# A change to a kernel

A Trainium2 kernel in raw Bass. Each change is traced through the code before it is run; then its result is given, and at the end why.

## The inputs

The reference program's inputs, by name, type and shape:

~~~text
x: float32 [1250, 768]
src: int32 [20000]
dst: int32 [20000]
edge_type_3: int32 [20000]
L0_gnn_W: float32 [768, 768]
L0_gnn_b: float32 [768]
L1_gnn_W1: float32 [3, 768, 768]
L1_gnn_q1: float32 [768, 4]
L1_gnn_k1: float32 [768, 4]
L1_gnn_b1: float32 [768]
L1_gnn_W2: float32 [3, 768, 768]
L1_gnn_q2: float32 [768, 1]
L1_gnn_k2: float32 [768, 1]
L1_gnn_b2: float32 [768]
~~~

## The kernel

This version passes the check below. Parts that the changes do not touch are left out, as marked.

~~~python
from contextlib import ExitStack
import concourse.bass as bass
from concourse import mybir
ALU = mybir.AluOpType
ACT = mybir.ActivationFunctionType
AX = mybir.AxisListType
F32 = mybir.dt.float32
BF16 = mybir.dt.bfloat16
F16 = mybir.dt.float16
I32 = mybir.dt.int32
ds = bass.ds
P = 128
N = 1250
E = 20000
D = 768
R = 3
NT = (N + P - 1) // P
NP_ = NT * P
KT = D // P
LAST = N - (NT - 1) * P
EP, EC = 125, 160
assert EP * EC == E
PAIR = 2 * P
MAXPAIRS = (E + NT * (PAIR - 1)) // PAIR
PAIRS_STEP = 3
NPAIR = R * NT * PAIRS_STEP
KB = 2 * PAIRS_STEP
SPREAD = 4
SPREAD_BANK = 2
MAX_AT = (1, 3, 5, 7, 8, 9)
MAX_STEPS = (R - 1) * len(MAX_AT)
SQ, SM = 32, 8
assert MAX_STEPS >= NT and len(MAX_AT) % 2 == 0
assert NPAIR >= MAXPAIRS + 2
T = 2 * NPAIR
HALF = D // 2
RING = 3
ROW = D + 4
GROUPS_W = {3: 2, 7: 2, 11: 1, 14: 1}
GROUPS_P = (2, 2, 2, 2, 1, 1, 1, 1, 1, 1)
ROUND = 12582912.0
NEG = -1.5e38
EPS_LN = 1e-5
EPS_Z = 1e-16
SLOPE = 0.2
def gnn_kernel(nc, x, src, dst, edge_type, W0, b0, W1, q1, k1, b1, W2, q2, k2, b2, out, debug=None):
    HEADS = {1: 4, 2: 1}
    Wd = {1: W1, 2: W2}
    qd = {1: q1, 2: q2}
    kd = {1: k1, 2: k2}
    bd = {0: b0, 1: b1, 2: b2}
    WIDTH = {0: D + 1, 1: D + HEADS[1], 2: D + HEADS[2]}
    rows = {l: nc.dram_tensor(f"rows{l}", [NP_ if l == 0 else R * NP_, WIDTH[l]], F32).ap() for l in (0, 1, 2)}
    keys = {l: nc.dram_tensor(f"keys{l}", [R * NP_, HEADS[l]], F32).ap() for l in (1, 2)}
    with ExitStack() as ctx:
        def sb(name, shape, dt=F32):
            return ctx.enter_context(nc.sbuf_tensor(name, shape, dt))
        def sem(name):
            return ctx.enter_context(nc.semaphore(name))
        ps = ctx.enter_context(nc.psum_tensor("ps", [P, 8, 512], F32))
        psf = ps[:, :, :].rearrange("p b c -> p (b c)")
        xs = sb("xs", [P, NT, D])
        hT = sb("hT", [P, KT, NP_])
        wreg = sb("wreg", [P, 2, KT, D])
        hw0 = wreg[:, :, :, :].rearrange("p a k d -> p (a k d)")[:, 0:NT * D].rearrange("p (t d) -> p t d", t=NT)
# ... lines 66 to 69 left out
        hn = sb("hn", [P, 2, D])
        stage = sb("stage", [P, 2, ROW])
        zw = sb("zw", [P, 2, 2, 4, P])
        negm = hn[:, 0, 0:4 * P].rearrange("p (a b c) -> p a b c", a=2, b=2)
        s16 = sb("s16", [P, 2, P], BF16)
        bias = sb("bias", [P, D])
        etmp = sb("etmp", [P, D])
# ... lines 77 to 79 left out
        def temp(words, dt=F32, parts=P):
            v = stf[0:parts, at[0]:at[0] + words]
            at[0] += words
            assert at[0] <= T * P // 2
            return v if dt == F32 else v.bitcast(dt)
# ... lines 85 to 101 left out
        PB = 8
# ... lines 103 to 107 left out
        iota_f = sb("iota_f", [P, T])
# ... lines 109 to 114 left out
        wqk = {l: sb(f"wqk{l}", [P, KT, 2, R * HEADS[l]]) for l in (1, 2)}
        qk1 = sb("qk1", [P, KT, 2, HEADS[1]])
        qkb = zw[:, :, :, :, :].rearrange("p a b h c -> p (a b h c)")[:, 0:2 * D].rearrange("p (a d) -> p a d", a=2)
        al = sb("al", [P, T * 4])
        fields = al[:, 0:2 * T].rearrange("p (f c) -> p f c", f=2)
        t_r = al[:, 2 * T:3 * T]
        t_s = al[:, 3 * T:4 * T]
        tl = sb("tl", [P, T])
        idx0 = sb("idx0", [P, T], I32)
        idxr = sb("idxr", [P, T + KB], I32)
        idxs = sb("idxs", [P, 2 * RING], I32)
        kidx = sb("kidx", [P, 2, 2 * PAIRS_STEP], I32)
        rmask = sb("rmask", [P, T, R])
        tot = sb("tot", [P, NT])
        cnt = sb("cnt", [P, NT])
        pstart = sb("pstart", [P, 2, NT + 6])
        base = sb("base", [P, NT])
        bounds = sb("bounds", [P, NT + 1], I32)
        deg = sb("deg", [P, NT])
        dinv = sb("dinv", [P, NT])
        stats = sb("stats", [P, 2, 6])
        mv = sb("mv", [P, NT, 2])
        vare = sb("vare", [P, NT])
        rstd = sb("rstd", [P, NT])
        kst = sb("kst", [P, R, NT, 4])
        q16 = sb("q16", [P, NT, 3, R * 4], BF16)
        m16 = sb("m16", [P, NT, 3, 4], BF16)
        mx = sb("mx", [P, NT, 4])
        mxr = sb("mxr", [P, NT, 4])
        kb = sb("kb", [P, 2, 2 * PAIRS_STEP, 4])
        qs = sb("qs", [P, T * 4])
        me = qs
        atmp = sb("atmp", [P, KB * 4])
        btmp = sb("btmp", [P, KB * 4])
        ctmp = sb("ctmp", [P, KB * 4])
        z = sb("z", [P, 4])
        rz = sb("rz", [P, 4])
        qe = ringf[:, 0:T * R * 4]
        s_x = [sem(f"s_x{i}") for i in range(4)]
        s_edges = sem("s_edges")
        s_w0 = sem("s_w0")
        s_qk = sem("s_qk")
        s_qkb = sem("s_qkb")
# ... lines 158 to 162 left out
        s_bias = [sem(f"s_bias{i}") for i in range(3)]
# ... lines 164 to 167 left out
        t_ready, t_free = sem("t_ready"), sem("t_free")
# ... lines 169 to 175 left out
        deg_ready, dinv_ready = sem("deg_ready"), sem("dinv_ready")
        hn_ready = sem("hn_ready")
        p_ready = sem("p_ready")
        hw_ready = sem("hw_ready")
# ... lines 180 to 183 left out
        w_in = {l: sem(f"w_in{l}") for l in (0, 1, 2)}
        w_used = {l: sem(f"w_used{l}") for l in (0, 1, 2)}
# ... lines 186 to 189 left out
        acc_free = {l: sem(f"acc_free{l}") for l in (0, 1, 2)}
        x1_ready = sem("x1_ready")
# ... lines 192 to 203 left out
        k_used = {l: sem(f"k_used{l}") for l in (1, 2)}
        k_ix = sem("k_ix")
        al_step = {l: sem(f"al_step{l}") for l in (1, 2)}
        nm_step = {l: sem(f"nm_step{l}") for l in (1, 2)}
        b_used = {l: sem(f"b_used{l}") for l in (1, 2)}
        m_chain = {l: sem(f"m_chain{l}") for l in (1, 2)}
        z_in = {l: sem(f"z_in{l}") for l in (1, 2)}
        z_done = {l: sem(f"z_done{l}") for l in (1, 2)}
        z_read = {l: sem(f"z_read{l}") for l in (1, 2)}
        m16_ready = sem("m16_ready")
        me_done = {l: sem(f"me_done{l}") for l in (1, 2)}
        al_ready, e_ready = sem("al_ready"), sem("e_ready")
        elu_in, elu_exp = sem("elu_in"), sem("elu_exp")
        rows_go = {l: sem(f"rows_go{l}") for l in (1, 2)}
        o_ready = sem("o_ready")
        s_out = sem("s_out")
        s_dbg = sem("s_dbg")
        NW = R * KT
        tbank = [2 * (n % 2) for n in range(NW + NT)] + [4 + 2 * (n % 2) for n in range(2 * NT)]
        def tbuf(n):
            return psf[:, tbank[n] * 512:tbank[n] * 512 + D]
        def load_bounds(eng):
            eng.wait_ge(bounds_ready, 1)
            return [0] + [eng.value_load(bounds[0:1, j:j + 1], min_val=j, max_val=MAXPAIRS) for j in range(1, NT + 1)]
        locals_ = dict(locals())
        block = ctx.enter_context(nc.Block())
        @block.sync
        def _(sp):
# ... lines 232 to 236 left out
            sp.wait_ge(xpad, 1)
            sp.dma_start(xs[0:LAST, NT - 1, :], x[(NT - 1) * P:N, :]).then_inc(s_x[3], 16)
            for a, v in enumerate((qd[1], kd[1])):
                with nc.allow_non_contiguous_dma(reason="small vectors"):
                    sp.dma_start(qk1[:, :, a, :], v.rearrange("(t p) h -> p t h", p=P)).then_inc(s_qk, 16)
            def prepare_load(l, r, buf):
                sp.dma_start(wreg[:, buf, :, :], Wd[l][r].rearrange("(k p) n -> p k n", p=P)).then_inc(wprep_in[buf], 16)
            prepare_load(1, 0, 0)
            prepare_load(1, 1, 1)
            for a, v in enumerate((qd[2], kd[2])):
                sp.dma_start(qkb[:, a, :], v.rearrange("d o -> (d o)").partition_broadcast(P)).then_inc(s_qkb, 16)
            sp.dma_start(bias[:, :], bd[0].partition_broadcast(P)).then_inc(s_bias[0], 16)
            sp.wait_ge(wt_used, KT)
            prepare_load(1, 2, 0)
# ... lines 251 to 256 left out
            for nt in range(NT):
                sp.wait_ge(hw_ready, 2 * nt + 2)
                sp.dma_start(rows[0][nt * P:(nt + 1) * P, 0:D], hw0[:, nt, :]).then_inc(s_rows0, 16)
            sp.wait_ge(dinv_ready, 1)
            with nc.allow_non_contiguous_dma(reason="one column"):
                sp.dma_start(rows[0].rearrange("(t p) d -> p t d", p=P)[:, :, D:D + 1], dinv[:, :].unsqueeze(2)).then_inc(s_rows0, 16)
            bnd = load_bounds(sp)
            groups = (bnd[NT] + (RING - 1)) // RING
            def relay(l):
                sp.sem_inc(g_in[l], 1)
                with sp.Fori(0, groups) as g:
                    for s in range(2 * RING):
                        sp.wait_ge(g_sem[l][s], 16 * (g + 1))
                        sp.sem_inc(g_in[l], 1)
            relay(0)
            def load_weights(l, r):
                sp.dma_start(wreg[:, r % 2, :, :], Wd[l][r].rearrange("(k p) n -> p k n", p=P)).then_inc(s_wb[l][r % 2], 16)
            sp.wait_ge(x1_ready, NT)
            sp.dma_start(bias[:, :], bd[1].partition_broadcast(P)).then_inc(s_bias[1], 16)
            for l in (1, 2):
                if l == 1:
# ... lines 278 to 302 left out
                if l == 1:
                    sp.wait_ge(hn_ready, 3 * NT)
                    sp.dma_start(bias[:, :], bd[2].partition_broadcast(P)).then_inc(s_bias[2], 16)
            for j in range(NT):
                n = P if j < NT - 1 else LAST
                sp.wait_ge(o_ready, j + 1)
                sp.dma_start(out[j * P:j * P + n, :], xs[0:n, j, :]).then_inc(s_out, 16)
            sp.wait_ge(s_out, 16 * NT)
            if debug:
# ... lines 312 to 316 left out
        def _(pool):
            nc.gpsimd.iota(iota_f[:, :], [[1, T]], base=0, channel_multiplier=0, allow_small_or_imprecise_dtypes=True).then_inc(pool_c, 1)
            nc.gpsimd.iota(iota_h[:, :], [[1, T]], base=0, channel_multiplier=0, allow_small_or_imprecise_dtypes=True).then_inc(pool_c, 1)
            nc.gpsimd.iota(iota_p[:, :], [[0, 1]], base=0, channel_multiplier=1, allow_small_or_imprecise_dtypes=True).then_inc(pool_c, 1)
# ... lines 321 to 338 left out
            pool.wait_ge(deg_ready, 1)
            nc.gpsimd.tensor_tensor(dinv[:, :], deg[:, :], half[:, :], ALU.pow).then_inc(dinv_ready, 1)
            bnd = load_bounds(pool)
            groups = (bnd[NT] + (RING - 1)) // RING
            def gather_rows(l, idx, ix0):
                with pool.Fori(0, groups) as g:
                    pool.wait_ge(g_in[l], 2 * RING * g + 1)
                    nc.gpsimd.tensor_copy(idxs[:, :], idx[:, ds(g * (2 * RING), 2 * RING)]).then_inc(ix, 1)
                    pool.wait_ge(ix, g + (ix0 + 1))
                    pool.sem_inc(turn, 1)
                    for s in range(2 * RING):
                        if s % 2 == 0:
                            pool.wait_ge(w_used[l], g * (2 * RING) + (s + 2))
                            pool.sem_inc(turn, 1)
                        nc.gpsimd.indirect_dma_start(ring[:, s, 0:WIDTH[l]], None, rows[l], bass.IndirectOffsetOnAxis(idxs[:, s:s + 1], 0)).then_inc(g_sem[l][s], 16)
# ... lines 354 to 360 left out
            for l in (1, 2):
                H = HEADS[l]
                batches2 = (bnd[NT] + (2 * PAIRS_STEP - 1)) // (2 * PAIRS_STEP)
                def ask_keys(hf, batch, n):
                    nc.gpsimd.tensor_copy(kidx[:, hf, :], idxr[:, ds(batch * KB, KB)]).then_inc(k_ix, 1)
                    pool.wait_ge(k_ix, n)
                    pool.sem_inc(turn, 1)
                    for s in range(KB):
                        nc.gpsimd.indirect_dma_start(kb[:, hf, s, 0:H], None, keys[l], bass.IndirectOffsetOnAxis(kidx[:, hf, s:s + 1], 0)).then_inc(k_in[l][hf], 16)
                def score(hf, g):
                    batch = 2 * g + hf
                    pool.wait_ge(k_in[l][hf], 16 * KB * g + 16 * KB)
                    nc.gpsimd.tensor_tensor(atmp[:, 0:KB * H].rearrange("p (c h) -> p c h", h=H), qs[:, ds(batch * (KB * H), KB * H)].rearrange("p (c h) -> p c h", h=H), kb[:, hf, :, 0:H], ALU.add).then_inc(k_used[l], 1)
                    pool.wait_ge(k_used[l], batch + 1)
                    pool.sem_inc(turn, 1)
                    nc.gpsimd.tensor_scalar(btmp[:, 0:KB * H], atmp[:, 0:KB * H], 0.0, SLOPE, ALU.min, ALU.mult).then_inc(b_used[l], 1)
                    nc.gpsimd.tensor_scalar(ctmp[:, 0:KB * H], atmp[:, 0:KB * H], 0.0, None, ALU.max).then_inc(b_used[l], 1)
                    pool.wait_ge(b_used[l], 2 * batch + 2)
                    nc.gpsimd.tensor_tensor(al[:, ds(batch * (KB * H), KB * H)], btmp[:, 0:KB * H], ctmp[:, 0:KB * H], ALU.add).then_inc(al_step[l], PAIRS_STEP)
                    pool.wait_ge(al_step[l], PAIRS_STEP * batch + PAIRS_STEP)
                pool.wait_ge(s_keys, 16 * R * l)
# ... lines 382 to 397 left out
        def _(act):
            def copy_t(n, out_ap, func=ACT.Copy):
                act.wait_ge(t_ready, n + 1)
                return nc.scalar.activation(out_ap, tbuf(n), func)
            for n in range(NW):
                if n >= 2:
                    act.wait_ge(wt_used, n - 1)
                copy_t(n, wt[n % 2]).then_inc(t_free, 1)
            act.wait_ge(wt_used, NW)
            nc.scalar.activation(wqk[1][:, :, :, :], ps[:, 4, 0:KT * 2 * R * HEADS[1]].rearrange("p (k a q) -> p k a q", k=KT, a=2), ACT.Copy).then_inc(wq_copied, 1)
            for nt in range(NT):
                n = NW + nt
                copy_t(n, hT[:, :, nt * P:(nt + 1) * P], ACT.Relu).then_inc(t_free, 1)
                if nt >= 1:
                    for h in range(2):
                        act.wait_ge(p_ready, 2 * (nt - 1) + h + 1)
                        nc.scalar.activation(hw0[:, nt - 1, h * HALF:(h + 1) * HALF], ps[:, 4 + h, 0:HALF], ACT.Copy).then_inc(hw_ready, 1)
            for h in range(2):
                act.wait_ge(p_ready, 2 * (NT - 1) + h + 1)
                nc.scalar.activation(hw0[:, NT - 1, h * HALF:(h + 1) * HALF], ps[:, 4 + h, 0:HALF], ACT.Copy).then_inc(hw_ready, 1)
            bnd = load_bounds(act)
            act.wait_ge(perm_in, EC)
            for k in range(2 * (SPREAD - 1)):
                nc.scalar.activation(stT[:, ds(bnd[NT] * PAIR + k * P, P)], zero16[:, 0:P], ACT.Copy).then_inc(st_tail, 1)
            with act.Fori(0, bnd[NT]) as i:
                act.wait_ge(st_ready, i + 2)
                nc.scalar.activation(stT[:, ds(i * PAIR, PAIR)], ps[:, ds(i % 2 + 6, 1), 0:P].bitcast(BF16), ACT.Copy).then_inc(st_copied, 1)
            for l in (1, 2):
                H = HEADS[l]
                if l == 1:
                    for nt in range(NT):
                        copy_t(NW + NT + nt, hT[:, :, nt * P:(nt + 1) * P], ACT.Relu).then_inc(t_free, 1)
                for r in range(R):
                    for nt in range(NT):
                        b = nt % 2
                        if r * NT + nt >= 2:
                            act.wait_ge(stage_out[l][b], r * (16 * NT // 2) + 16 * (nt // 2))
                        for h in range(2):
                            act.wait_ge(p_ready, r * (2 * NT) + (2 * NT * (1 + R * (l - 1)) + 2 * nt + h + 1))
                            if H == 4:
                                o = stage[:, b, h * 2 * (HALF // 2 + 1):(h + 1) * 2 * (HALF // 2 + 1)].rearrange("p (a c) -> p a c", a=2)[:, :, 0:HALF // 2]
                                i_ = ps[:, 2 * b + h, 0:HALF].rearrange("p (a c) -> p a c", a=2)
                            else:
                                o = stage[:, b, h * HALF:(h + 1) * HALF]
                                i_ = ps[:, 2 * b + h, 0:HALF]
                            nc.scalar.activation(o, i_, ACT.Copy).then_inc(stage_in[l], 1)
                act.wait_ge(al_ready, l)
                nc.scalar.activation(al[:, 0:T * H], me[:, 0:T * H], ACT.Exp).then_inc(e_ready, 1)
                if l == 1:
                    for j in range(NT):
                        act.wait_ge(elu_in, j + 1)
                        nc.scalar.activation(etmp[:, :], etmp[:, :], ACT.Exp).then_inc(elu_exp, 1)
                        if j >= 1:
                            copy_t(NW + 2 * NT + j - 1, hT[:, :, (j - 1) * P:j * P]).then_inc(t_free, 1)
                    copy_t(NW + 3 * NT - 1, hT[:, :, (NT - 1) * P:NT * P]).then_inc(t_free, 1)
        @block.vector
        def _(dve):
            chain = [0]
            def link(ins):
                chain[0] += 1
                ins.then_inc(dve_c, 1)
                dve.wait_ge(dve_c, chain[0])
            V = nc.vector
            V.memset(xs[96:P, NT - 1, :], 0.0).then_inc(xpad, 1)
            dve.wait_ge(pool_c, 7)
            V.tensor_scalar(ident[:, :], iota_f[:, 0:P], iota_p[:, 0:1], None, ALU.is_equal).then_inc(consts, 1)
            V.tensor_scalar(ident16[:, :], iota_f[:, 0:P], iota_p[:, 0:1], None, ALU.is_equal).then_inc(consts, 1)
            V.tensor_scalar(upper[:, :], iota_f[0:EP, 0:P], iota_p[0:EP, 0:1], None, ALU.is_gt).then_inc(consts, 1)
            dve.wait_ge(s_edges, 48)
            link(V.tensor_copy(e_f, e_i))
# ... lines 468 to 506 left out
            def moments(j):
                V.bn_stats(stats[:, 0, :], xs[:, j, 0:HALF])
                link(V.bn_stats(stats[:, 1, :], xs[:, j, HALF:D]))
                link(V.bn_aggr(mv[:, j, :], stats[:, :, :].rearrange("p a c -> p (a c)")))
# ... lines 511 to 518 left out
            def edge_groups(first, count):
                with dve.Fori(first, first + count) as g:
                    for b in range(PB):
                        c = ds(g * PB + b, 1)
                        dve.wait_ge(perm_free, g * PB + (b + 1))
                        V.tensor_scalar(oh_lo[:, b, :], iota_h[0:EP, 0:P], slot_lo[:, c], None, ALU.is_equal)
                        V.tensor_scalar(oh_hi[:, b, 0, :], iota_h[0:EP, :], slot_hi[:, c], field1[:, c], ALU.is_equal, ALU.mult)
                        V.tensor_scalar(oh_hi[:, b, 1, :], iota_h[0:EP, :], slot_hi[:, c], field2[:, c], ALU.is_equal, ALU.mult).then_inc(perm_in, 1)
            def prepare(r):
                dve.wait_ge(wprep_in[1], 16 * (2 + r))
                if r == 0:
                    dve.wait_ge(s_qkb, 32)
                for k in range(KT):
                    for a in range(2):
                        n = (r * KT + k) * 2 + a
                        if n >= 2:
                            dve.wait_ge(ttr, n - 1)
                        V.tensor_tensor_reduce(stage[:, a, 0:D], wreg[:, 1, k, :], qkb[:, a, :], 1.0, 0.0, ALU.mult, ALU.add, wqk[2][:, k, a, r:r + 1]).then_inc(ttr, 1)
                dve.wait_ge(ttr, 2 * KT * (r + 1))
                dve.sem_inc(wq2_done, 1)
            sorted_ = sum(GROUPS_W.values())
            edge_groups(0, sorted_)
            for j in range(NT):
                if j >= 2:
                    dve.wait_ge(t_ready, NW + j - 1)
                V.tensor_scalar(hn[:, j % 2, :], xs[:, j, :], mv[:, j, 0:1], rstd[:, j:j + 1], ALU.subtract, ALU.mult).then_inc(hn_ready, 1)
                edge_groups(sorted_, GROUPS_P[j])
                sorted_ += GROUPS_P[j]
# ... lines 547 to 555 left out
            link(V.tensor_scalar(t_r[:, :], t_r[:, :], ROUND, None, ALU.add))
            link(V.tensor_scalar(t_r[:, :], t_r[:, :], -ROUND, 0.0, ALU.add, ALU.max))
            link(V.scalar_tensor_tensor(tl[:, :], t_r[:, :], -float(P), fields[:, 1, :], ALU.mult, ALU.add))
            link(V.tensor_scalar(tl[:, :], tl[:, :], -1.0, None, ALU.add))
            for r in range(R):
                V.tensor_scalar(rmask[:, :, r], t_r[:, :], float(r), None, ALU.is_equal)
            link(V.scalar_tensor_tensor(t_s[:, :], t_r[:, :], float(NP_), t_s[:, :], ALU.mult, ALU.add))
            V.tensor_copy(idxr[:, 0:T], t_s[:, :]).then_inc(slots_ready, 1)
            dve.wait_ge(slots_ready, 1)
            bnd = load_bounds(dve)
            groups = (bnd[NT] + (RING - 1)) // RING
            batches2 = (bnd[NT] + (2 * PAIRS_STEP - 1)) // (2 * PAIRS_STEP)
            def finish0(j):
                dve.wait_ge(w_used[0], 2 * bnd[j + 1] + 2 * RING)
                if j == 0:
                    dve.wait_ge(dinv_ready, 1)
                    dve.wait_ge(s_bias[0], 16)
                bk = 2 * (j % 2)
                link(V.scalar_tensor_tensor(etmp[:, :].rearrange("p (a c) -> p a c", a=2), hw0[:, j, :].rearrange("p (a c) -> p a c", a=2), dinv[:, j:j + 1], ps[:, bk:bk + 2, 0:HALF], ALU.mult, ALU.add))
                dve.sem_inc(acc_free[0], 1)
                link(V.scalar_tensor_tensor(xs[:, j, :], etmp[:, :], dinv[:, j:j + 1], xs[:, j, :], ALU.mult, ALU.add))
                V.tensor_tensor(xs[:, j, :], xs[:, j, :], bias[:, :], ALU.add).then_inc(x1_ready, 1)
                dve.wait_ge(x1_ready, j + 1)
                moments(j)
            for j in range(NT):
                with dve.Fori(bnd[j], bnd[j + 1]) as i:
                    for b in range(2):
                        t = 2 * i + b
                        if b == 0:
                            dve.wait_ge(st_ready, i + 1)
                        V.tensor_scalar(s16[:, b, :], iota_h[:, 0:P], tl[:, ds(t, 1)], None, ALU.is_equal).then_inc(o16_in, 1)
                        dve.wait_ge(g_in[0], t + 2)
                        dve.wait_ge(w_used[0], t + (2 * RING - 1))
                        V.tensor_scalar(zw[:, 0, b, 0, :], iota_f[:, 0:P], tl[:, ds(t, 1)], ring[:, ds((i % RING) * 2 + b, 1), D:D + 1].rearrange("p a c -> p (a c)"), ALU.is_equal, ALU.mult).then_inc(w_in[0], 1)
                if j >= 1:
                    finish0(j - 1)
            finish0(NT - 1)
            V.tensor_scalar(vare[:, :], mv[:, :, 1], EPS_LN, None, ALU.add).then_inc(var_ready, 1)
            def spread_banks(width, stride):
                per = 512 // stride
                for a in range(-(-NPAIR // per)):
                    n = min(per, NPAIR - a * per)
                    c = (SPREAD_BANK + a) * 512
                    v = psf[:, c:c + n * stride].rearrange("p (i x) -> p i x", x=stride)[:, :, 0:2 * width]
                    yield 2 * a * per, 2 * n, v
            for l in (1, 2):
                H = HEADS[l]
                if l == 1:
                    dve.wait_ge(rstd_ready, 2)
                    for j in range(NT):
                        dve.wait_ge(t_ready, NW + NT + j - 1)
                        V.tensor_scalar(hn[:, j % 2, :], xs[:, j, :], mv[:, j, 0:1], rstd[:, j:j + 1], ALU.subtract, ALU.mult).then_inc(hn_ready, 1)
                if l == 2:
                    dve.wait_ge(s_keys, 16 * R)
# ... lines 610 to 619 left out
                dve.sem_inc(q16_ready, 1)
                dve.wait_ge(g_in[l - 1], 2 * RING * groups + 1)
                dve.wait_ge(qe_done[l], 1)
                for t0, n, v in spread_banks(R * H, SQ):
                    for b in range(2):
                        last = V.tensor_tensor(qe[:, 0:T * R * H].rearrange("p (i b r h) -> p b i r h", b=2, r=R, h=H)[:, b, t0 // 2:(t0 + n) // 2],
                                               v.rearrange("p i (b r h) -> p b i r h", b=2, r=R)[:, b],
                                               rmask[:, :, :].rearrange("p (i b) r -> p b i r", b=2)[:, b, t0 // 2:(t0 + n) // 2].unsqueeze(3).to_broadcast([P, n // 2, R, H]), ALU.mult)
                link(last)
                dve.sem_inc(spread_read, 1)
                V.tensor_reduce(qs[:, 0:T * H].rearrange("p (t h) -> p t h", h=H), qe[:, 0:T * R * H].rearrange("p (t r h) -> p t h r", r=R, h=H), AX.X, ALU.add).then_inc(rows_go[l], 1)
                dve.wait_ge(rows_go[l], 1)
                dve.sem_inc(qs_ready, 1)
                def maxima(j):
                    bk = 4 + 2 * (j % 2)
                    dve.wait_ge(z_done[l], j + 1)
                    V.tensor_reduce(mx[:, j, 0:H], psf[:, bk * 512:bk * 512 + 2 * H * P].rearrange("p (b h e) -> p h b e", b=2, h=H), AX.XY, ALU.max).then_inc(z_read[l], 1)
                def mask(i, b):
                    V.tensor_scalar(negm[:, ds(i % 2, 1), b, :].rearrange("p a c -> p (a c)"), iota_f[:, 0:P], tl[:, ds(2 * i + b, 1)], NEG, ALU.not_equal, ALU.mult).then_inc(nm_step[l], 1)
                dve.sem_inc(m_chain[l], 1)
                for b in range(2):
                    V.tensor_scalar(negm[:, 0, b, :], iota_f[:, 0:P], tl[:, b:b + 1], NEG, ALU.not_equal, ALU.mult).then_inc(nm_step[l], 1)
                for j in range(NT):
                    run = zw[:, j % 2, :, 0:H, :]
                    if j >= 2:
                        dve.wait_ge(z_done[l], j - 1)
                    V.memset(run, 2 * NEG).then_inc(m_chain[l], 2)
                    with dve.Fori(bnd[j], bnd[j + 1]) as i:
                        dve.wait_ge(al_step[l], i + 1)
                        for b in range(2):
# ... lines 650 to 654 left out
                            mask(i + 1, b)
                    dve.wait_ge(m_chain[l], 2 * bnd[j + 1] + (2 * j + 3))
                    dve.sem_inc(z_in[l], 1)
                    if j >= 1:
# ... lines 659 to 664 left out
                    link(V.tensor_copy(m16[:, :, part, 0:H], mxr[:, :, 0:H]))
                    if part < 2:
                        link(V.tensor_tensor(mxr[:, :, 0:H], mxr[:, :, 0:H], m16[:, :, part, 0:H], ALU.subtract))
                dve.wait_ge(al_step[l], 6 * batches2)
                dve.sem_inc(m16_ready, 1)
                dve.wait_ge(me_done[l], 1)
                for t0, n, v in spread_banks(H, SM):
                    last = V.tensor_tensor(me[:, t0 * H:(t0 + n) * H].rearrange("p (i x) -> p i x", x=2 * H), al[:, t0 * H:(t0 + n) * H].rearrange("p (i x) -> p i x", x=2 * H), v, ALU.subtract)
                link(last)
                dve.sem_inc(spread_read, 1)
                V.tensor_scalar(me[:, 0:T * H], me[:, 0:T * H], 0.0, None, ALU.min).then_inc(al_ready, 1)
                dve.wait_ge(e_ready, l)
                def finish(j):
                    dve.wait_ge(w_used[l], 2 * bnd[j + 1] + 2 * RING)
                    if j == 0:
                        dve.wait_ge(s_bias[l], 16)
                    bk = 2 * (j % 2)
                    W = HALF // 2 + 1
                    if l == 1:
                        zs = ps[:, bk:bk + 2, 0:2 * W].rearrange("p a (b c) -> p a b c", b=2)[:, :, :, W - 1]
                        link(V.tensor_scalar(z[:, 0:4].rearrange("p (a b) -> p a b", a=2), zs, EPS_Z, None, ALU.add))
                        link(V.reciprocal(rz[:, :], z[:, :]))
                        dve.wait_ge(t_ready, NW + 2 * NT + j - 1)
                        for h in range(4):
                            o = slice(h * (D // 4), (h + 1) * (D // 4))
                            last = V.scalar_tensor_tensor(hn[:, j % 2, o], ps[:, bk + h // 2, (h % 2) * W:(h % 2) * W + D // 4], rz[:, h:h + 1], bias[:, o], ALU.mult, ALU.add)
                        link(last)
                        if j >= 1:
                            dve.wait_ge(elu_exp, j)
                        dve.sem_inc(acc_free[l], 1)
                        V.tensor_scalar(etmp[:, :], hn[:, j % 2, :], 0.0, None, ALU.min).then_inc(elu_in, 1)
                        dve.wait_ge(elu_exp, j + 1)
                        V.scalar_tensor_tensor(hn[:, j % 2, :], etmp[:, :], -1.0, hn[:, j % 2, :], ALU.add, ALU.max).then_inc(hn_ready, 1)
                    else:
                        link(V.tensor_scalar(z[:, 0:1], ps[:, bk + 1, HALF:HALF + 1], EPS_Z, None, ALU.add))
                        link(V.reciprocal(rz[:, 0:1], z[:, 0:1]))
                        link(V.scalar_tensor_tensor(xs[:, j, :].rearrange("p (a c) -> p a c", a=2), ps[:, bk:bk + 2, 0:HALF], rz[:, 0:1], xs[:, j, :].rearrange("p (a c) -> p a c", a=2), ALU.mult, ALU.add))
                        dve.sem_inc(acc_free[l], 1)
                        V.tensor_tensor(xs[:, j, :], xs[:, j, :], bias[:, :], ALU.add).then_inc(o_ready, 1)
                for j in range(NT):
                    with dve.Fori(bnd[j], bnd[j + 1]) as i:
                        for b in range(2):
                            t = 2 * i + b
                            dve.wait_ge(w_used[l], t + (2 * RING - 1))
                            for h in range(H):
                                last = V.tensor_scalar(zw[:, 0, b, h, :], iota_f[:, 0:P], tl[:, ds(t, 1)], al[:, ds(t * H + h, 1)], ALU.is_equal, ALU.mult)
                            last.then_inc(w_in[l], 1)
                    if j >= 1:
                        finish(j - 1)
                finish(NT - 1)
        @block.tensor
        def _(pe):
            mm = nc.tensor.matmul
            def transposes(n, tile):
                for k in range(KT):
                    last = nc.tensor.transpose(tbuf(n)[:, k * P:(k + 1) * P], tile(k), ident[:, :])
                last.then_inc(t_ready, 1)
            pe.wait_ge(consts, 3)
            pe.wait_ge(s_qk, 32)
            def wq_tile(n):
                r, k = n // KT, n % KT
                H = HEADS[1]
                pe.wait_ge(t_free, n + 1)
                o = ps[:, 4, 0:KT * 2 * R * H].rearrange("p (k a r h) -> p k a r h", k=KT, a=2, r=R)[:, k, :, r, :]
                for f in range(KT):
                    last = mm(o, wt[n % 2][:, f * P:(f + 1) * P], qk1[:, f, :, :], start=(f == 0), stop=(f == KT - 1))
                last.then_inc(wt_used, 1)
            def sort_group(g):
                c = PB * g
                if g == 0:
                    pe.wait_ge(perm_in, 1)
                    mm(ps[:, 6, 0:2 * T], zero16[0:EP, 0:P], zero16[0:EP, 0:2 * T], start=True, stop=False, skip_group_check=True)
                    mm(ps[:, 7, 0:NT], zero16[0:EP, 0:P], zero16[0:EP, 0:NT], start=True, stop=False, skip_group_check=True)
                for b in range(PB):
                    pe.wait_ge(perm_in, c + b + 1)
                    mm(ps[:, 6, 0:2 * T], oh_lo[:, b, :], oh_hi[:, b, :, :].rearrange("p f c -> p (f c)"), start=False, stop=False, skip_group_check=True)
                    pe.wait_ge(tg_in, c + b + 2)
                    mm(ps[:, 7, 0:NT], oh_tg[:, b, :], bucket[:, :, c + b], start=False, stop=False, skip_group_check=True).then_inc(perm_free, 1)
            sorted_ = 0
            for n in range(NW):
                r, k = n // KT, n % KT
                if n >= 2:
                    pe.wait_ge(t_free, n - 1)
                if k == 0:
                    pe.wait_ge(wprep_in[r % 2], 16 * (r // 2 + 1))
# ... lines 750 to 763 left out
            for nt in range(NT):
                n = NW + nt
                pe.wait_ge(hn_ready, nt + 1)
                pe.wait_ge(t_free, n - 1)
                for k in range(KT):
                    last = nc.tensor.transpose(tbuf(n)[:, k * P:(k + 1) * P], hn[:, nt % 2, k * P:(k + 1) * P], ident[:, :])
                last.then_inc(t_ready, 1)
                for g in range(GROUPS_P[nt]):
                    sort_group(sorted_)
                    sorted_ += 1
                pe.wait_ge(t_free, n + 1)
                for h in range(2):
                    if nt >= 1:
                        pe.wait_ge(hw_ready, 2 * (nt - 1) + h + 1)
                    for k in range(KT):
                        last = mm(ps[:, 4 + h, 0:HALF], hT[:, k, nt * P:(nt + 1) * P], w0s[:, k, h * HALF:(h + 1) * HALF], start=(k == 0), stop=(k == KT - 1))
# ... lines 780 to 782 left out
            def open_acc(l, j):
                if j >= 2:
                    pe.wait_ge(acc_free[l], j - 1)
                for a in range(2):
                    mm(ps[:, 2 * (j % 2) + a, 0:HALF + 2], zero16[:, 0:P], zero16[:, 0:HALF + 2], start=True, stop=False, skip_group_check=True)
            def spread(parts, width, stride, done):
                first = SPREAD_BANK * 512
                for a in range(-(-NPAIR * stride // 512)):
                    mm(psf[:, first + a * 512:first + (a + 1) * 512], zero16[:, 0:P], zero16[:, 0:512], start=True, stop=True)
                for j in range(NT):
                    with pe.Fori(bnd[j], bnd[j + 1], SPREAD) as i:
                        for k in range(2 * SPREAD):
                            for part in range(3):
                                last = mm(psf[:, ds(i * stride + (first + k // 2 * stride + k % 2 * width), width)], stT[:, ds(i * PAIR + k * P, P)], parts[:, j, part, 0:width], start=(part == 0), stop=(part == 2))
                last.then_inc(done, 1)
# ... lines 798 to 800 left out
            for j in range(NT):
                open_acc(0, j)
                with pe.Fori(bnd[j], bnd[j + 1]) as i:
# ... lines 804 to 808 left out
                    for b in range(2):
                        pe.wait_ge(w_in[0], 2 * i + (b + 1))
                        for a in range(2):
                            last = mm(ps[:, 2 * (j % 2) + a, 0:HALF], zw[:, 0, b, 0, :], ring[:, ds((i % RING) * 2 + b, 1), a * HALF:(a + 1) * HALF].rearrange("p o c -> p (o c)"), start=False, stop=False, skip_group_check=True)
                        last.then_inc(w_used[0], 1)
            for l in (1, 2):
                H = HEADS[l]
                if l == 1:
                    pe.wait_ge(st_copied, bnd[NT] + 2)
                    for nt in range(NT):
                        n = NW + NT + nt
                        pe.wait_ge(hn_ready, NT + nt + 1)
                        pe.wait_ge(t_free, n - 1)
                        for k in range(KT):
                            last = nc.tensor.transpose(tbuf(n)[:, k * P:(k + 1) * P], hn[:, nt % 2, k * P:(k + 1) * P], ident[:, :])
                        last.then_inc(t_ready, 1)
                pe.wait_ge(t_free, NW + (l + 1) * NT)
                pe.wait_ge(acc_free[l - 1], NT)
                for nt in range(NT):
                    for k in range(KT):
# ... lines 829 to 836 left out
                def project(r, nt):
                    for h in range(2):
                        pe.wait_ge(stage_in[l], r * (2 * NT) + (2 * nt + h + 1))
                        for k in range(KT):
                            o = ds(r % 2, 1)
                            last = mm(ps[:, 2 * (nt % 2) + h, 0:HALF], hT[:, k, nt * P:(nt + 1) * P], wreg[:, o, k, h * HALF:(h + 1) * HALF].rearrange("p o c -> p (o c)"), start=(k == 0), stop=(k == KT - 1))
                        last.then_inc(p_ready, 1)
# ... lines 844 to 865 left out
                for j in range(NT + 1):
                    if j < NT:
                        open_acc(l, j)
                        with pe.Fori(bnd[j], bnd[j + 1]) as i:
                            for b in range(2):
                                pe.wait_ge(w_in[l], 2 * i + (b + 1))
                                pe.wait_ge(g_in[l], 2 * i + (b + 2))
                                row = ring[:, ds((i % RING) * 2 + b, 1), :].rearrange("p o c -> p (o c)")
                                W = HALF // 2 + 1
                                if H == 4:
                                    for h in range(H):
                                        last = mm(ps[:, 2 * (j % 2) + h // 2, (h % 2) * W:(h % 2 + 1) * W], zw[:, 0, b, h, :], row[:, h * W:(h + 1) * W], start=False, stop=False, skip_group_check=True)
                                else:
                                    mm(ps[:, 2 * (j % 2), 0:HALF], zw[:, 0, b, 0, :], row[:, 0:HALF], start=False, stop=False, skip_group_check=True)
                                    last = mm(ps[:, 2 * (j % 2) + 1, 0:HALF + 1], zw[:, 0, b, 0, :], row[:, HALF:D + 1], start=False, stop=False, skip_group_check=True)
                                last.then_inc(w_used[l], 1)
                    if l == 1 and j >= 2:
                        for nt in ([j - 2] if j < NT else [j - 2, j - 1]):
                            n = NW + 2 * NT + nt
                            pe.wait_ge(hn_ready, 2 * NT + nt + 1)
                            pe.wait_ge(t_free, n - 1)
                            for k in range(KT):
                                last = nc.tensor.transpose(tbuf(n)[:, k * P:(k + 1) * P], hn[:, nt % 2, k * P:(k + 1) * P], ident[:, :])
                            last.then_inc(t_ready, 1)
_INS = ['x', 'src', 'dst', 'edge_type_3', 'L0_gnn_W', 'L0_gnn_b', 'L1_gnn_W1', 'L1_gnn_q1', 'L1_gnn_k1', 'L1_gnn_b1',
        'L1_gnn_W2', 'L1_gnn_q2', 'L1_gnn_k2', 'L1_gnn_b2']
def kernel(**inputs):
    import numpy as _np
    import concourse.bacc as _bacc
    from concourse import mybir as _mybir
# ... lines 896 to 898 left out
    for name in _INS:
        a = _np.ascontiguousarray(inputs[name])
        arrays[f"in_{name}"] = a
        args.append(nc.dram_tensor(f"in_{name}", a.shape, _mybir.dt.from_np(a.dtype), kind="ExternalInput").ap())
    out = nc.dram_tensor("out_x", (N, D), F32, kind="ExternalOutput").ap()
# ... lines 904 to 907 left out
~~~

## The check

Each version is built for the chip and then run in the instruction-level simulator with its race detector on. The run must end, and the outputs must be finite and agree with the reference within bounds. A version can fail by a data race, a semaphore race, a deadlock, NaN or inf, wrong values, a read of memory that it has not written, or a refusal by the build. The simulator fills memory that was never written with NaN and refuses most reads of bytes that still belong to an earlier tile.

## Change 1, to the kernel above

~~~diff
--- before.py
+++ after.py
@@ -34,7 +34,7 @@
 assert NPAIR >= MAXPAIRS + 2
 T = 2 * NPAIR
 HALF = D // 2
-RING = 3
+RING = 4
 ROW = D + 4
 GROUPS_W = {3: 2, 7: 2, 11: 1, 14: 1}
 GROUPS_P = (2, 2, 2, 2, 1, 1, 1, 1, 1, 1)
@@ -124,7 +124,7 @@
         idxr = sb("idxr", [P, T + KB], I32)
         idxs = sb("idxs", [P, 2 * RING], I32)
         kidx = sb("kidx", [P, 2, 2 * PAIRS_STEP], I32)
-        rmask = sb("rmask", [P, T, R])
+        rmask = sb("rmask", [P, T, R], BF16)
         tot = sb("tot", [P, NT])
         cnt = sb("cnt", [P, NT])
         pstart = sb("pstart", [P, 2, NT + 6])
@@ -132,6 +132,7 @@
         bounds = sb("bounds", [P, NT + 1], I32)
         deg = sb("deg", [P, NT])
         dinv = sb("dinv", [P, NT])
+        dinv2 = sb("dinv2", [P, NT])
         stats = sb("stats", [P, 2, 6])
         mv = sb("mv", [P, NT, 2])
         vare = sb("vare", [P, NT])
@@ -142,7 +143,7 @@
         mx = sb("mx", [P, NT, 4])
         mxr = sb("mxr", [P, NT, 4])
         kb = sb("kb", [P, 2, 2 * PAIRS_STEP, 4])
-        qs = sb("qs", [P, T * 4])
+        qs = etmp[:, 0:T * 4]
         me = qs
         atmp = sb("atmp", [P, KB * 4])
         btmp = sb("btmp", [P, KB * 4])
@@ -213,7 +214,8 @@
         m16_ready = sem("m16_ready")
         me_done = {l: sem(f"me_done{l}") for l in (1, 2)}
         al_ready, e_ready = sem("al_ready"), sem("e_ready")
-        elu_in, elu_exp = sem("elu_in"), sem("elu_exp")
+        rz_ready, divided = sem("rz_ready"), sem("divided")
+        elu_in, elu_neg, elu_exp = sem("elu_in"), sem("elu_neg"), sem("elu_exp")
         rows_go = {l: sem(f"rows_go{l}") for l in (1, 2)}
         o_ready = sem("o_ready")
         s_out = sem("s_out")
@@ -444,12 +446,25 @@
                 act.wait_ge(al_ready, l)
                 nc.scalar.activation(al[:, 0:T * H], me[:, 0:T * H], ACT.Exp).then_inc(e_ready, 1)
                 if l == 1:
+                    W = HALF // 2 + 1
                     for j in range(NT):
+                        act.wait_ge(rz_ready, j + 1)
+                        act.wait_ge(t_ready, NW + 2 * NT + j - 1)
+                        for h in range(4):
+                            last = nc.scalar.activation(hn[:, j % 2, h * (D // 4):(h + 1) * (D // 4)], ps[:, 2 * (j % 2) + h // 2, (h % 2) * W:(h % 2) * W + D // 4], ACT.Copy, scale=rz[:, h:h + 1])
+                        last.then_inc(divided, 1)
+                        act.wait_ge(divided, j + 1)
+                        act.sem_inc(acc_free[1], 1)
                         act.wait_ge(elu_in, j + 1)
-                        nc.scalar.activation(etmp[:, :], etmp[:, :], ACT.Exp).then_inc(elu_exp, 1)
                         if j >= 1:
-                            copy_t(NW + 2 * NT + j - 1, hT[:, :, (j - 1) * P:j * P]).then_inc(t_free, 1)
-                    copy_t(NW + 3 * NT - 1, hT[:, :, (NT - 1) * P:NT * P]).then_inc(t_free, 1)
+                            act.wait_ge(hn_ready, 2 * NT + j)
+                        nc.scalar.activation(etmp[:, :], hn[:, j % 2, :], ACT.Relu, scale=-1.0).then_inc(elu_neg, 1)
+                        act.wait_ge(elu_neg, j + 1)
+                        nc.scalar.activation(etmp[:, :], etmp[:, :], ACT.Exp, scale=-1.0).then_inc(elu_exp, 1)
+                        if j >= 2:
+                            copy_t(NW + 2 * NT + j - 2, hT[:, :, (j - 2) * P:(j - 1) * P]).then_inc(t_free, 1)
+                    for j in (NT - 2, NT - 1):
+                        copy_t(NW + 2 * NT + j, hT[:, :, j * P:(j + 1) * P]).then_inc(t_free, 1)
         @block.vector
         def _(dve):
             chain = [0]
@@ -565,17 +580,23 @@
             bnd = load_bounds(dve)
             groups = (bnd[NT] + (RING - 1)) // RING
             batches2 = (bnd[NT] + (2 * PAIRS_STEP - 1)) // (2 * PAIRS_STEP)
+            dve.wait_ge(dinv_ready, 1)
+            dve.wait_ge(s_bias[0], 16)
+            dve.wait_ge(hw_ready, 2 * NT)
+            link(V.tensor_tensor(dinv2[:, :], dinv[:, :], dinv[:, :], ALU.mult))
+            for j in range(NT):
+                last = V.scalar_tensor_tensor(xs[:, j, :], hw0[:, j, :], dinv2[:, j:j + 1], xs[:, j, :], ALU.mult, ALU.add)
+            link(last)
+            for j in range(NT):
+                last = V.tensor_tensor(xs[:, j, :], xs[:, j, :], bias[:, :], ALU.add)
+            link(last)
             def finish0(j):
                 dve.wait_ge(w_used[0], 2 * bnd[j + 1] + 2 * RING)
-                if j == 0:
-                    dve.wait_ge(dinv_ready, 1)
-                    dve.wait_ge(s_bias[0], 16)
+                x2 = xs[:, j, :].rearrange("p (a c) -> p a c", a=2)
                 bk = 2 * (j % 2)
-                link(V.scalar_tensor_tensor(etmp[:, :].rearrange("p (a c) -> p a c", a=2), hw0[:, j, :].rearrange("p (a c) -> p a c", a=2), dinv[:, j:j + 1], ps[:, bk:bk + 2, 0:HALF], ALU.mult, ALU.add))
+                link(V.scalar_tensor_tensor(x2, ps[:, bk:bk + 2, 0:HALF], dinv[:, j:j + 1], x2, ALU.mult, ALU.add))
                 dve.sem_inc(acc_free[0], 1)
-                link(V.scalar_tensor_tensor(xs[:, j, :], etmp[:, :], dinv[:, j:j + 1], xs[:, j, :], ALU.mult, ALU.add))
-                V.tensor_tensor(xs[:, j, :], xs[:, j, :], bias[:, :], ALU.add).then_inc(x1_ready, 1)
-                dve.wait_ge(x1_ready, j + 1)
+                dve.sem_inc(x1_ready, 1)
                 moments(j)
             for j in range(NT):
                 with dve.Fori(bnd[j], bnd[j + 1]) as i:
@@ -630,6 +651,11 @@
                 V.tensor_reduce(qs[:, 0:T * H].rearrange("p (t h) -> p t h", h=H), qe[:, 0:T * R * H].rearrange("p (t r h) -> p t h r", r=R, h=H), AX.X, ALU.add).then_inc(rows_go[l], 1)
                 dve.wait_ge(rows_go[l], 1)
                 dve.sem_inc(qs_ready, 1)
+                if l == 2:
+                    dve.wait_ge(s_bias[2], 16)
+                    for j in range(NT):
+                        last = V.tensor_tensor(xs[:, j, :], xs[:, j, :], bias[:, :], ALU.add)
+                    link(last)
                 def maxima(j):
                     bk = 4 + 2 * (j % 2)
                     dve.wait_ge(z_done[l], j + 1)
@@ -674,44 +700,51 @@
                 dve.sem_inc(spread_read, 1)
                 V.tensor_scalar(me[:, 0:T * H], me[:, 0:T * H], 0.0, None, ALU.min).then_inc(al_ready, 1)
                 dve.wait_ge(e_ready, l)
-                def finish(j):
+                def sums(j):
                     dve.wait_ge(w_used[l], 2 * bnd[j + 1] + 2 * RING)
-                    if j == 0:
-                        dve.wait_ge(s_bias[l], 16)
                     bk = 2 * (j % 2)
                     W = HALF // 2 + 1
                     if l == 1:
                         zs = ps[:, bk:bk + 2, 0:2 * W].rearrange("p a (b c) -> p a b c", b=2)[:, :, :, W - 1]
                         link(V.tensor_scalar(z[:, 0:4].rearrange("p (a b) -> p a b", a=2), zs, EPS_Z, None, ALU.add))
-                        link(V.reciprocal(rz[:, :], z[:, :]))
-                        dve.wait_ge(t_ready, NW + 2 * NT + j - 1)
-                        for h in range(4):
-                            o = slice(h * (D // 4), (h + 1) * (D // 4))
-                            last = V.scalar_tensor_tensor(hn[:, j % 2, o], ps[:, bk + h // 2, (h % 2) * W:(h % 2) * W + D // 4], rz[:, h:h + 1], bias[:, o], ALU.mult, ALU.add)
-                        link(last)
-                        if j >= 1:
-                            dve.wait_ge(elu_exp, j)
-                        dve.sem_inc(acc_free[l], 1)
-                        V.tensor_scalar(etmp[:, :], hn[:, j % 2, :], 0.0, None, ALU.min).then_inc(elu_in, 1)
-                        dve.wait_ge(elu_exp, j + 1)
-                        V.scalar_tensor_tensor(hn[:, j % 2, :], etmp[:, :], -1.0, hn[:, j % 2, :], ALU.add, ALU.max).then_inc(hn_ready, 1)
                     else:
                         link(V.tensor_scalar(z[:, 0:1], ps[:, bk + 1, HALF:HALF + 1], EPS_Z, None, ALU.add))
-                        link(V.reciprocal(rz[:, 0:1], z[:, 0:1]))
-                        link(V.scalar_tensor_tensor(xs[:, j, :].rearrange("p (a c) -> p a c", a=2), ps[:, bk:bk + 2, 0:HALF], rz[:, 0:1], xs[:, j, :].rearrange("p (a c) -> p a c", a=2), ALU.mult, ALU.add))
-                        dve.sem_inc(acc_free[l], 1)
-                        V.tensor_tensor(xs[:, j, :], xs[:, j, :], bias[:, :], ALU.add).then_inc(o_ready, 1)
-                for j in range(NT):
-                    with dve.Fori(bnd[j], bnd[j + 1]) as i:
-                        for b in range(2):
-                            t = 2 * i + b
-                            dve.wait_ge(w_used[l], t + (2 * RING - 1))
-                            for h in range(H):
-                                last = V.tensor_scalar(zw[:, 0, b, h, :], iota_f[:, 0:P], tl[:, ds(t, 1)], al[:, ds(t * H + h, 1)], ALU.is_equal, ALU.mult)
-                            last.then_inc(w_in[l], 1)
+                    link(V.reciprocal(rz[:, 0:H], z[:, 0:H]))
+                def add_bias(j):
+                    if j == 0:
+                        dve.wait_ge(s_bias[1], 16)
+                    dve.wait_ge(divided, j + 1)
+                    V.tensor_tensor(hn[:, j % 2, :], hn[:, j % 2, :], bias[:, :], ALU.add).then_inc(elu_in, 1)
+                    dve.wait_ge(elu_in, j + 1)
+                def elu(j):
+                    dve.wait_ge(elu_exp, j + 1)
+                    V.scalar_tensor_tensor(hn[:, j % 2, :], etmp[:, :], -1.0, hn[:, j % 2, :], ALU.add, ALU.max).then_inc(hn_ready, 1)
+                def residual(j):
+                    x2 = xs[:, j, :].rearrange("p (a c) -> p a c", a=2)
+                    bk = 2 * (j % 2)
+                    V.scalar_tensor_tensor(x2, ps[:, bk:bk + 2, 0:HALF], rz[:, 0:1], x2, ALU.mult, ALU.add).then_inc(o_ready, 1)
+                    dve.wait_ge(o_ready, j + 1)
+                    dve.sem_inc(acc_free[l], 1)
+                for j in range(NT + 1):
+                    if j < NT:
+                        with dve.Fori(bnd[j], bnd[j + 1]) as i:
+                            for b in range(2):
+                                t = 2 * i + b
+                                dve.wait_ge(w_used[l], t + (2 * RING - 1))
+                                for h in range(H):
+                                    last = V.tensor_scalar(zw[:, 0, b, h, :], iota_f[:, 0:P], tl[:, ds(t, 1)], al[:, ds(t * H + h, 1)], ALU.is_equal, ALU.mult)
+                                last.then_inc(w_in[l], 1)
                     if j >= 1:
-                        finish(j - 1)
-                finish(NT - 1)
+                        sums(j - 1)
+                        if l == 1:
+                            dve.sem_inc(rz_ready, 1)
+                            if j >= 2:
+                                elu(j - 2)
+                            add_bias(j - 1)
+                        else:
+                            residual(j - 1)
+                if l == 1:
+                    elu(NT - 1)
         @block.tensor
         def _(pe):
             mm = nc.tensor.matmul
@@ -879,8 +912,8 @@
                                     mm(ps[:, 2 * (j % 2), 0:HALF], zw[:, 0, b, 0, :], row[:, 0:HALF], start=False, stop=False, skip_group_check=True)
                                     last = mm(ps[:, 2 * (j % 2) + 1, 0:HALF + 1], zw[:, 0, b, 0, :], row[:, HALF:D + 1], start=False, stop=False, skip_group_check=True)
                                 last.then_inc(w_used[l], 1)
-                    if l == 1 and j >= 2:
-                        for nt in ([j - 2] if j < NT else [j - 2, j - 1]):
+                    if l == 1 and j >= 3:
+                        for nt in ([j - 3] if j < NT else [j - 3, j - 2, j - 1]):
                             n = NW + 2 * NT + nt
                             pe.wait_ge(hn_ready, 2 * NT + nt + 1)
                             pe.wait_ge(t_free, n - 1)
~~~

### Trace

1. Inventory.
- `RING` 3→4: the ring's slots, `idxs`, `groups`, the `g_sem`, `g_in` and `w_used` thresholds, and `i % RING`.
- `rmask` becomes BF16. `dinv2` [128,10] is new. `qs` and `me` become `etmp[:, 0:T*4]`.
- Semaphores `rz_ready`, `divided` and `elu_neg` are added.
- ACT, layer 1: division from PSUM banks 0-3 into `hn`, `acc_free[1]`, Relu and Exp in `etmp`, and transpose copies one tile later.
- DVE, layer 0: self term and bias are added to `xs` beforehand; `finish0` shrinks.
- DVE, layer 2: `bias` is added to `xs` after `qs`.
- DVE: `finish` is split into `sums`, `add_bias`, `elu` and `residual`.
- PE: layer 1 transposes lag by three instead of two.

2. Ring bounds. NT=10, NPAIR=90, T=180, MAXPAIRS=22550//256=88. With 88 pairs `groups` is 22, and the last index column is 22*8-1=175, inside `idx0` (180) and `idxr` (186). Group 0 has `pool.wait_ge(w_used[l], g * (2 * RING) + (s + 2))` = 2, 4, 6, 8. DVE's `t + (2 * RING - 1)` is 7 at t=0, and `finish0` expects 2*bnd+8. These agree with an opening credit of 2*RING, whose line is left out. In the last group Pool needs at most 8*22=176, below 2*88+8=184. `relay` and `g_in` (2*RING*groups+1) scale together. Slot `(i % 4)*2+b` matches t mod 8.

3. Space and semaphores. If ring rows follow ROW, the ring grows 2*772*4=6176 bytes. `qs` returns 2880 and `rmask` 1080; `dinv2` and `idxs` add 48. The net is about 2.2 KB per partition. The total cannot be formed, because allocations are left out. Semaphores grow by three, plus two per layer for `g_sem`; that total is also partly unseen.

4. `rmask` in BF16 holds only 0 and 1, which is exact. `qe` multiplies a PSUM fp32 operand by it, so one input is in PSUM, which the Trainium skill permits. Output is fp32 SBUF, so no low-precision sum arises.

5. Does `qs` in `etmp` collide? T*4=720 fits in 768. Layer 0 printed code no longer touches `etmp`. In layer 1, Pool reads `qs` in `score`; DVE writes `me` only after `al_step` reaches `6 * batches2`. ACT reads `me` in the Exp with `e_ready`; DVE waits `e_ready` before `sums`, and ACT's first Relu follows `rz_ready` and `elu_in`, so the old reads are finished. Layer 2 rewrites `qs` on DVE after `elu(9)`, which waited `elu_exp` 10; ACT has no later use of `etmp` until the next Exp, behind `al_ready`. Closed by those waits, with left-out lines as the only reserve.

6. Layer 0 prologue. Can `dve.wait_ge(hw_ready, 2 * NT)` stall? ACT's 20 increments need `p_ready` and `t_ready`; PE needs `hn_ready` up to 10 and `perm_in`, which DVE issued earlier. ACT waits on `st_ready` only after those copies. `dinv_ready` needs only `deg_ready`, and the bias DMA is early on SP. No cycle appears.
`dinv2` is linked before use as a pointer scalar, as the Vector page's same-engine read-after-write warning requires. Each `xs` loop ends in `link(last)` before the next stage reads. `hw0` lies in `wreg`; its reads precede `x1_ready`, which gates the reloads of `load_weights`. The result is x + dinv²·hw0 + bias + dinv·acc, the old expression. `bias` reads are linked before `x1_ready` lets SP overwrite it.

7. `finish0`: the in-place `scalar_tensor_tensor` takes one PSUM input and is linked before `acc_free[0]`, `x1_ready` and `moments`. Closed.

8. ELU values. etmp = relu(-h), then exp(-etmp) = exp(min(h,0)), then max(e-1, h). Right for both signs. `add_bias` supplies the bias before Relu. Copy with `scale=rz[:, h:h + 1]` is a [128,1] pointer scale, which the ScalarE pages allow, and it reads PSUM into SBUF.

9. Does layer 1 hang? First trips: DVE j=1 produces tile 1's weights, then `sums(0)`, `rz_ready`=1, and waits `divided` 1. ACT j=0 waits `t_ready` NW+19, met since layer 1's opening transposes give NW+20. It divides and raises `acc_free[1]` to 1. `add_bias(0)` gives `elu_in` 1; ACT runs Relu and Exp. PE tile 1 needs no `acc_free`; tile 2 needs 1, now present. DVE j=2: tile 2, `sums(1)`, `elu(0)` giving `hn_ready` 21, `add_bias(1)`. ACT j=1 needs `hn_ready` 21 before Relu: given.
Middle: ACT j=5 waits `t_ready` NW+24, tile 3's transpose. PE issues it in iteration 6 after tile 6's matmuls, needing `hn_ready` 24, which `elu(3)` gives in DVE iteration 5, and `t_free` NW+22, meaning copies through tile 1, done in ACT iteration 3. Tile 6's own `open_acc` needs `acc_free` 5 from division 4, which waits on tile 2's transpose in PE iteration 5. All point backwards.
DVE iteration 6 does tile 6's weights, `sums(5)`, `rz_ready`, `elu(4)`; its `elu_exp` 5 came from ACT j=4, whose Exp precedes its copy of tile 2.
Last: PE iteration 10 transposes tiles 7, 8, 9. Tile 7 needs `elu(7)`, from DVE iteration 9, and lets ACT divide tile 9. ACT copies tile 7 after Exp 9, then tiles 8 and 9. Tile 9's transpose needs `t_free` through tile 7, plus `elu(9)`. No cycle.

10. Overlaps there. ACT writes `hn[j%2]` after tile j-2's transpose finished. `negm` lies in `hn[:, 0]`, but its DVE uses precede `rz_ready`. Relu j overwrites `etmp` only after `hn_ready` 20+j, hence after `elu(j-1)` read it. `elu(j)` writes `hn` only after Exp j, which follows Relu's completion through `elu_neg`. `rz` is rewritten by `sums(j+1)` after `add_bias(j)` waited `divided`. PSUM: DVE's `zs` read is linked before ACT reads those banks; PE is on the other pair, and reopens this one only after `divided` and `acc_free[1]`. Transposes use banks 4-7.

11. Layer 2. SP loads bias 2 after `hn_ready` 30, which follows every `add_bias`; SP does this in its l=1 pass, so the DVE wait on `s_bias[2]` cannot cycle. The `xs` addition is linked. `residual` computes acc·rz + x + bias, waits `o_ready`, then frees the bank; SP stores after `o_ready`. `reciprocal` over `0:H` covers exactly the defined `z` columns. Layer 2's `negm` write follows `qe_done[2]`, which PE raises in left-out code, apparently after its last transposes.

12. Forecast: a pass is likely. The riskiest new access is ACT's Relu into the single `etmp`, closed by `act.wait_ge(hn_ready, 2 * NT + j)`. What remains open is the SBUF total with the larger ring, and left-out lines that could hold a fixed ring size.

Verdict before the run: it passes the check (chance of passing: 82 in 100).

### Result

The version passed the check.

## Why change 1 passed

A near version failed with a data race:

~~~text
RaceCondition: Single-core race (core 0)
READ(wreg) without proper synchronization with prior op WRITE(wreg) which is Activation instruction #46, but this READ is only synchronized with Activation instructions through #44.
Prior Instruction I-1260 : ACT Activation wait:S[p_ready]>=17 out=[dt.float32@wreg_set+6144:[[9216, 128], [1, 384]]] in=[dt.float32@ps_set+2048:[[4096, 128], [1, 384]], 0, 1, 0] func=ActivationFunctionType.Copy  update:S[hw_ready]++1
[cut]
~~~

From that version to this one:

~~~diff
--- before.py
+++ after.py
@@ -583,4 +583,5 @@
             dve.wait_ge(dinv_ready, 1)
             dve.wait_ge(s_bias[0], 16)
+            dve.wait_ge(hw_ready, 2 * NT)
             link(V.tensor_tensor(dinv2[:, :], dinv[:, :], dinv[:, :], ALU.mult))
             for j in range(NT):
~~~

The most exposed place is the layer 0 self term. It used to sit in `finish0`. It now runs for all ten tiles before any aggregation, reading `hw0`, which ACT writes and which lies in `wreg`. `dve.wait_ge(hw_ready, 2 * NT)` keeps it right: ACT adds one per half tile, so 20 means all ten tiles are written.

The near version differs by that line alone. Its message names ACT's write after `p_ready>=17` at offset 6144. That is 8*768, the first half of tile 8, which raises `hw_ready` to 17. The reader is likely the `scalar_tensor_tensor` with `hw0[:, j, :]` at j=8; the message does not name it.

Synchronization reached only #44. The printed code likely explains this: PE's tile 8 projection waits for `hw_ready` 16, and sorting work that DVE later depends on follows it. Neither `dinv_ready` nor `s_bias[0]` covers the last four ACT writes.

In the passing kernel before the change, the read stood behind the `g_in[0]` and `w_used[0]` waits. SP stores rows only after `hw_ready`, so the gathers likely carried the order; the wait joining them is in left-out lines.

The rule, from the message and the Trainium skill's account of independent engines: a cross-engine read needs a semaphore that covers its writer.

On a chip. No chip run of this version is shown, and a pass in the simulator leaves that open.

The trace in hindsight. Step 6 decided most: it quoted the decisive wait, but tested it only as a possible stall and never asked whether the `hw0` writes were finished without it. The final step named ACT's Relu into `etmp` as the riskiest access instead. The counts in steps 9 and 10 recompute: `t_ready` NW+24 at j=5 is tile 3, and `hn_ready` 20+j follows `elu(j-1)`. Steps 2, 3, 5 and 11 leaned on left-out lines for the opening credit, the ring's size, `etmp` uses and `qe_done`. The pass settles the doubts about space and, in the simulator, about a fixed ring size.

To carry over. When a read of another engine's output is hoisted ahead of a loop whose waits ordered it indirectly, check that the new place has a wait counting every one of those writes, here 2 per tile for 10 tiles. Test that wait both for a stall and for what it orders.
